# Starting credits for the matmul, bias and store counters, and a new order of the Vector engine's turning work in the pair-interaction kernel

A Trainium2 kernel in raw Bass, reviewed for correctness before it was run.

## The reference

~~~python
import numpy as np
import jax
import jax.numpy as jnp
def _softmax(x, axis=-1):
    return jax.nn.softmax(x, axis=axis)
def _gelu(x):
    return jax.nn.gelu(x, approximate=True)
def _silu(x):
    return jax.nn.silu(x)
def _sigmoid(x):
    return jax.nn.sigmoid(x)
def _layernorm(x, axis=-1, eps=1e-05):
    m = jnp.mean(x, axis=axis, keepdims=True)
    v = jnp.var(x, axis=axis, keepdims=True)
    return (x - m) / jnp.sqrt(v + eps)
def _scatter_add(tgt, idx, src, axis=0):
    return tgt.at[idx].add(src)
def _segment_sum(src, seg, n):
    return jax.ops.segment_sum(src, seg, n)
kernel_name = 'mk_rec_standalone_d1_rec_r8_7e6605'
def setup_inputs(seed: int=0):
    np.random.seed(seed)
    _w = jnp.asarray
    def _rec_inputs():
        import jax
        import jax.numpy as jnp
        _rk = jax.random.key(seed)
        r_emb_inputs = 7.22013e-05 + 1.00017 * jax.random.normal(jax.random.fold_in(_rk, 1), (2048, 16, 256), jnp.float32)
        return r_emb_inputs
    r_emb_inputs = _rec_inputs()
    def _L0_rec_setup():
        import jax, jax.numpy as jnp
        import numpy as np
        NUM_FIELDS = 16
        EMBED = 256
        BATCH = 256
        NUM_PAIRS = NUM_FIELDS * (NUM_FIELDS - 1) // 2
        key = jax.random.key(seed)
        k1, k2, k3 = jax.random.split(key, 3)
        emb_inputs = jax.random.normal(k1, (BATCH, NUM_FIELDS, EMBED), dtype=jnp.float32)
        bound = 1.0 / np.sqrt(NUM_PAIRS)
        weight = jax.random.uniform(k2, (NUM_PAIRS, EMBED, EMBED), dtype=jnp.float32, minval=-bound, maxval=bound)
        bias = jax.random.uniform(k3, (NUM_PAIRS, EMBED), dtype=jnp.float32, minval=-bound, maxval=bound)
        return {'emb_inputs': emb_inputs, 'weight': weight, 'bias': bias}
    _L0_rec_all = _L0_rec_setup()
    _L0_rec_in = {k: v for k, v in _L0_rec_all.items() if k in ('weight', 'bias')}
    del _L0_rec_all
    return {'r_emb_inputs': r_emb_inputs, 'L0_rec_weight': _L0_rec_in['weight'], 'L0_rec_bias': _L0_rec_in['bias']}
def reference(r_emb_inputs, L0_rec_weight, L0_rec_bias):
    import jax
    import jax.numpy as jnp
    def _L0_rec_ref(emb_inputs, weight, bias):
        import jax, jax.numpy as jnp
        import numpy as np
        NUM_FIELDS = 16
        EMBED = 256
        BATCH = 256
        NUM_PAIRS = NUM_FIELDS * (NUM_FIELDS - 1) // 2
        row_idx, col_idx = np.triu_indices(NUM_FIELDS, k=1)
        p = emb_inputs[:, row_idx]
        q = emb_inputs[:, col_idx]
        out = jnp.einsum('bpe,pef->bpf', p, weight) * q + bias
        return out
    y = _L0_rec_ref(r_emb_inputs, L0_rec_weight, L0_rec_bias)
    return y
_drawn_inputs = setup_inputs
def setup_inputs(seed=0):
    import zlib
    import numpy as np
    out = dict(_drawn_inputs(seed))
    spreads = {}
    factors = {}
    for name, (base, spread) in spreads.items():
        noise = np.random.default_rng([zlib.crc32(name.encode()), seed]).standard_normal(out[name].shape)
        drawn = base * np.exp(spread * noise) if base else spread * noise
        out[name] = jnp.asarray(drawn.astype(out[name].dtype))
    for name, factor in factors.items():
        out[name] = (out[name] * factor).astype(out[name].dtype)
    return out
~~~

## The kernel before

This version passed the check below.

~~~python
from contextlib import ExitStack, contextmanager
from typing import NamedTuple
import concourse.bass as bass
from concourse import mybir
F32 = mybir.dt.float32
F32R = mybir.dt.float32r
ALU = mybir.AluOpType
P = 128
FIELDS = 16
EMBED = 256
BATCH = 2048
PAIRS = FIELDS * (FIELDS - 1) // 2
BLOCKS = 2
TILES = BATCH // P // BLOCKS
STEP_TILES = 2
STEPS = TILES // STEP_TILES
CHUNKS = EMBED // P
HI, LO = 0, 1
ROWS = FIELDS - 1
EVEN_GROUPS = (FIELDS - 2) // 2
LAST_K = EVEN_GROUPS
BLOCK_GROUPS = (LAST_K + 1) ** 2
class Group(NamedTuple):
    seq: object
    before: object
    pair: object
    j: object
    width: int
    parity: int
    row: object
    next_i: object
    first: bool
    last: bool
class Walk:
    def __init__(self, eng):
        self.eng = eng
        self.seq = eng.alloc_register("groups_so_far")
        self.before = eng.alloc_register("group_before")
        self.pair = eng.alloc_register("pairs_so_far")
        eng.reg_mov(self.seq, 0)
        eng.reg_mov(self.before, 0)
    def bounded(self, value, high):
        return self.eng.bass.s_assert_within(value, 0, high, skip_runtime_bounds_check_because="the loops' ranges bound it")
    def start_block(self):
        self.eng.reg_mov(self.pair, 0)
    def one(self, group, blk, k, i, g, width, first=False, last=False):
        seq = self.eng.snap(self.bounded(self.eng.snap(self.seq), BLOCKS * BLOCK_GROUPS - 1))
        pair = self.eng.snap(self.bounded(self.eng.snap(self.pair), PAIRS - width))
        j = FIELDS - 1 if width == 1 else self.bounded(2 * k + i + 1 + 2 * g, FIELDS - width)
        before = self.eng.snap(self.before)
        group(Group(seq, before, pair, j, width, i, ROWS * blk + 2 * k + i, 2 * k + i + 1, first, last))
        self.eng.reg_mov(self.before, self.seq)
        self.eng.reg_add(self.seq, self.seq, 1)
        self.eng.reg_add(self.pair, self.pair, width)
    def row_pair(self, blk, k, group):
        if isinstance(k, int) and k == LAST_K:
            self.one(group, blk, k, 0, None, 1, last=True)
            return
        for i in range(2):
            self.one(group, blk, k, i, 0, 2, first=True)
            if not (isinstance(k, int) and k == LAST_K - 1):
                with self.eng.Fori(1, EVEN_GROUPS - k) as g:
                    self.one(group, blk, k, i, g, 2)
            if i == 0:
                self.one(group, blk, k, i, None, 1)
    def block(self, blk, group):
        with self.eng.Fori(0, LAST_K - 1) as k:
            self.row_pair(blk, k, group)
        self.row_pair(blk, LAST_K - 1, group)
        self.row_pair(blk, LAST_K, group)
def interaction_kernel(nc: bass.Bass, x: bass.AP, weight: bass.AP, bias: bass.AP, out: bass.AP):
    assert x.shape == (BATCH, FIELDS, EMBED) and weight.shape == (PAIRS, EMBED, EMBED)
    assert bias.shape == (PAIRS, EMBED) and out.shape == (BATCH, PAIRS, EMBED)
    with ExitStack() as ctx:
        def sbuf(name, shape, dtype):
            return ctx.enter_context(nc.sbuf_tensor(name, shape, dtype))
        def sem(name):
            return ctx.enter_context(nc.semaphore(name))
        rows = sbuf("rows", [P, TILES, FIELDS * EMBED], F32)
        turned = sbuf("turned", [P, 2, TILES, 2, CHUNKS, P], F32R)
        unturned = sbuf("unturned", [P, 2, STEP_TILES, EMBED], F32)
        w_raw = sbuf("w_raw", [P, 2, CHUNKS, EMBED], F32)
        w_split = sbuf("w_split", [P, 2, 2, 2, CHUNKS, EMBED], F32R)
        bias_all = sbuf("bias_all", [P, 2, 2 * EMBED], F32)
        staged = sbuf("staged", [P, STEPS, STEP_TILES, 2 * EMBED], F32)
        identity = sbuf("identity", [P, P], F32)
        slots = ctx.enter_context(nc.psum_tensor("slots", [P, STEPS, STEP_TILES, 2 * EMBED], F32))
        identity_zero = sem("identity_zero")
        identity_ready = sem("identity_ready")
        x_landed = sem("x_landed")
        w_landed = sem("w_landed")
        bias_landed = sem("bias_landed")
        w_hi_ready = sem("w_hi_ready")
        w_lo_ready = sem("w_lo_ready")
        unturned_ready = sem("unturned_ready")
        turned_psum = sem("turned_psum")
        turned_hi = sem("turned_hi")
        turned_lo = sem("turned_lo")
        matmul_done = sem("matmul_done")
        slot_drained = sem("slot_drained")
        bias_added = sem("bias_added")
        stored = [sem(f"stored_{s}") for s in range(STEPS)]
        x_cols = x.rearrange("(t p) n f -> p t (n f)", p=P)
        out_cols = out.rearrange("(t p) n f -> p t (n f)", p=P)
        w_rows = weight.rearrange("n (p c) f -> p n (c f)", c=CHUNKS)
        def step_tiles(s):
            return slice(STEP_TILES * s, STEP_TILES * (s + 1))
        def turning_slot(s):
            return (s + 2) % STEPS
        block = ctx.enter_context(nc.Block())
        @block.sync
        def _(sp):
            def load_fields(blk, m):
                if not (isinstance(m, int) and blk == 0 and m == 0):
                    sp.wait_ge(x_landed, 16 * (FIELDS // 2 * blk + m))
                sp.dma_start(rows[:, :, bass.ds(2 * EMBED * m, 2 * EMBED)],
                             x_cols[:, blk * TILES:(blk + 1) * TILES, bass.ds(2 * EMBED * m, 2 * EMBED)]
                             ).then_inc(x_landed, 16)
            earlier_bias_loads = sp.alloc_register("earlier_bias_loads")
            def load_group(g, start=False):
                sp.reg_mov(earlier_bias_loads, 16 * g.seq)
                if not start:
                    sp.wait_ge(w_lo_ready, g.seq)
                sp.dma_start(w_raw[:, 0:g.width].rearrange("p n c f -> p n (c f)"),
                             w_rows[:, bass.ds(g.pair, g.width), :]).then_inc(w_landed, 16)
                if start:
                    load_fields(0, 0)
                else:
                    sp.wait_ge(bias_added, STEPS * g.before)
                    sp.wait_ge(bias_landed, earlier_bias_loads)
                sp.dma_start(bias_all[:, bass.ds(g.seq % 2, 1), 0:g.width * EMBED],
                             bias[bass.ds(g.pair, g.width), :].rearrange("n f -> (n f)")
                             .unsqueeze(0).partition_broadcast(P)
                             ).then_inc(bias_landed, 16)
            def first_row_group(g):
                start = g.parity == 0 and g.first
                load_group(g, start)
                if g.parity == 0 and g.width == 2:
                    load_fields(0, 1 if start else walk.bounded((g.j + 1) // 2, FIELDS // 2 - 1))
            def row_pair_of_block_0(k):
                def load(g):
                    load_group(g)
                    if g.parity == 1 and g.first:
                        sp.wait_ge(slot_drained, STEPS * g.before)
                        load_fields(1, k - 1)
                walk.row_pair(0, k, load)
            def next_block_group(g):
                load_group(g)
                if g.parity == 0 and g.first:
                    sp.wait_ge(slot_drained, STEPS + STEPS * BLOCK_GROUPS)
                    load_fields(1, LAST_K - 1)
                    load_fields(1, LAST_K)
            walk = Walk(sp)
            walk.start_block()
            walk.row_pair(0, 0, first_row_group)
            with sp.Fori(1, LAST_K - 1) as k:
                row_pair_of_block_0(k)
            row_pair_of_block_0(LAST_K - 1)
            walk.row_pair(0, LAST_K, load_group)
            walk.start_block()
            walk.row_pair(1, 0, next_block_group)
            with sp.Fori(1, LAST_K - 1) as k:
                walk.row_pair(1, k, load_group)
            walk.row_pair(1, LAST_K - 1, load_group)
            walk.row_pair(1, LAST_K, load_group)
        @block.tensor
        def _(pe):
            def turn(row, s, parity):
                pe.wait_ge(unturned_ready, STEPS * row + s + 1)
                for t in range(STEP_TILES):
                    for c in range(CHUNKS):
                        at = P * (CHUNKS * t + c)
                        mm = pe.transpose(slots[:, turning_slot(s), 0, at:at + P],
                                          unturned[:, s % 2, t, c::CHUNKS], identity[:, :])
                mm.then_inc(turned_psum, 1)
            def group(g):
                cols = g.width * EMBED
                pe.wait_ge(w_hi_ready, g.seq + 1)
                pe.wait_ge(w_lo_ready, g.seq + 1)
                weights = w_split[:, bass.ds(g.seq % 2, 1)]
                for s in range(STEPS):
                    pe.wait_ge(slot_drained, STEPS * g.seq + s + 1)
                    turnings = STEPS * (g.row if g.first or g.last else g.row + 1)
                    turnings = turnings + turning_slot(s) + 1 if s < 2 else None
                    if g.first and s >= 2:
                        turnings = STEPS * (g.row + 1) + s - 1
                    if turnings is not None:
                        pe.wait_ge(turned_hi, turnings)
                        pe.wait_ge(turned_lo, turnings)
                    for t in range(STEP_TILES):
                        sums = slots[:, s, t, 0:cols]
                        for c in range(CHUNKS):
                            for part, parts in ((HI, (HI, LO)), (LO, (HI,))):
                                p = turned[:, g.parity, STEP_TILES * s + t, part, c, :]
                                for w in parts:
                                    mm = pe.matmul(sums, p,
                                                   weights[:, :, w, 0:g.width, c, :].rearrange("p o n f -> p (o n) f"),
                                                   start=(c == 0 and part == HI and w == HI),
                                                   stop=(c == CHUNKS - 1 and part == LO))
                    mm.then_inc(matmul_done, 1)
                    if g.first:
                        pe.wait_ge(slot_drained, STEPS * g.seq + s + 3)
                        turn(g.row + 1, s, 1 - g.parity)
            pe.wait_ge(identity_ready, 1)
            walk = Walk(pe)
            with pe.Fori(0, BLOCKS) as blk:
                walk.start_block()
                pe.wait_ge(slot_drained, STEPS + STEPS * BLOCK_GROUPS * blk)
                for s in range(STEPS):
                    turn(ROWS * blk, s, 0)
                walk.block(blk, group)
        @block.scalar
        def _(act):
            def split_turned(row, s, parity):
                act.wait_ge(turned_psum, STEPS * row + s + 1)
                nc.scalar.copy(turned[:, parity, step_tiles(s), HI].rearrange("p t c b -> p t (c b)"),
                               slots[:, turning_slot(s), 0, :].rearrange("p (t e) -> p t e", t=STEP_TILES)
                               ).then_inc(turned_hi, 1)
            def split_weights(seq, done):
                act.wait_ge(w_landed, 16 * (seq + 1))
                act.wait_ge(matmul_done, done)
                nc.scalar.copy(w_split[:, bass.ds(seq % 2, 1), HI].rearrange("p o n c f -> p (o n c f)"),
                               w_raw[:].rearrange("p n c f -> p (n c f)")).then_inc(w_hi_ready, 1)
            def store(blk, g, s):
                act.wait_ge(bias_added, STEPS * g.seq + s + 1)
                act.dma_start(out_cols[:, bass.ds(blk * TILES + STEP_TILES * s, STEP_TILES),
                                       bass.ds(g.pair * EMBED, g.width * EMBED)],
                              staged[:, s, :, 0:g.width * EMBED]).then_inc(stored[s], 16)
            walk = Walk(act)
            with act.Fori(0, BLOCKS) as blk:
                walk.start_block()
                def group(g):
                    if g.first:
                        split_turned(g.row + 1, 0, 1 - g.parity)
                    if not g.last:
                        split_weights(g.seq + 1, STEPS * g.seq)
                    for s in range(STEPS):
                        if g.first and s < STEPS - 1:
                            split_turned(g.row + 1, s + 1, 1 - g.parity)
                        store(blk, g, s)
                for s in range(STEPS):
                    split_turned(ROWS * blk, s, 0)
                split_weights(BLOCK_GROUPS * blk, STEPS * BLOCK_GROUPS * blk)
                walk.block(blk, group)
            for s in range(STEPS):
                act.wait_ge(stored[s], 16 * BLOCKS * BLOCK_GROUPS)
        @block.vector
        def _(dve):
            def fetch(i, s):
                nc.vector.tensor_copy(unturned[:, s % 2], rows[:, step_tiles(s), bass.ds(i * EMBED, EMBED)]
                                      ).then_inc(unturned_ready, 1)
            def split_turned(row, s, parity):
                dve.wait_ge(turned_hi, STEPS * row + s + 1)
                high = turned[:, parity, step_tiles(s), HI].rearrange("p t c b -> p t (c b)")
                nc.vector.tensor_tensor(turned[:, parity, step_tiles(s), LO].rearrange("p t c b -> p t (c b)"),
                                        slots[:, turning_slot(s), 0, :].rearrange("p (t e) -> p t e", t=STEP_TILES),
                                        high.bitcast(F32), ALU.subtract).then_inc(turned_lo, 1)
            def split_weights(seq):
                dve.wait_ge(w_hi_ready, seq + 1)
                half = w_split[:, bass.ds(seq % 2, 1)]
                nc.vector.tensor_tensor(half[:, :, LO].rearrange("p o n c f -> p (o n c f)"),
                                        w_raw[:].rearrange("p n c f -> p (n c f)"),
                                        half[:, :, HI].rearrange("p o n c f -> p (o n c f)").bitcast(F32),
                                        ALU.subtract).then_inc(w_lo_ready, 1)
            nc.vector.memset(staged[:, 0, 0, 0:2], 0.0).then_inc(slot_drained, STEPS)
            walk = Walk(dve)
            with dve.Fori(0, BLOCKS) as blk:
                walk.start_block()
                def group(g):
                    cols = g.width * EMBED
                    if g.first:
                        fetch(g.next_i, 0)
                        fetch(g.next_i, 1)
                    dve.wait_ge(x_landed, 16 * (FIELDS // 2 * blk + (g.j + g.width - 1) // 2 + 1))
                    for s in range(STEPS):
                        dve.wait_ge(matmul_done, STEPS * g.seq + s + 1)
                        dve.wait_ge(stored[s], 16 * g.seq)
                        nc.vector.tensor_tensor(staged[:, s, :, 0:cols], slots[:, s, :, 0:cols],
                                                rows[:, step_tiles(s), bass.ds(g.j * EMBED, cols)],
                                                ALU.mult).then_inc(slot_drained, 1)
                        if g.first and s >= 1:
                            split_turned(g.row + 1, s - 1, 1 - g.parity)
                            if s + 1 < STEPS:
                                fetch(g.next_i, s + 1)
                        if s == 1 and not g.last:
                            split_weights(g.seq + 1)
                    if g.first:
                        split_turned(g.row + 1, STEPS - 1, 1 - g.parity)
                dve.wait_ge(x_landed, 16 * (FIELDS // 2 * blk + 1))
                fetch(0, 0)
                fetch(0, 1)
                for s in range(STEPS):
                    split_turned(ROWS * blk, s, 0)
                    if s + 2 < STEPS:
                        fetch(0, s + 2)
                split_weights(BLOCK_GROUPS * blk)
                walk.block(blk, group)
        @block.gpsimd
        def _(pool):
            nc.gpsimd.memset(identity[:], 0.0).then_inc(identity_zero, 1)
            pool.wait_ge(identity_zero, 1)
            nc.gpsimd.affine_select(out=identity[:], in_=identity[:], compare_op=ALU.not_equal, fill=1.0,
                                    base=0, pattern=[[-1, P]], channel_multiplier=1).then_inc(identity_ready, 1)
            products = [pool.alloc_register(f"products_{n}") for n in range(2)]
            pool.reg_mov(products[0], STEPS + 1)
            def group(g):
                cols = g.width * EMBED
                biases = bias_all[:, bass.ds(g.seq % 2, 1), 0:cols].to_broadcast([P, STEP_TILES, cols])
                pool.wait_ge(bias_landed, 16 * (g.seq + 1))
                for s in range(STEPS):
                    pool.wait_ge(slot_drained, products[s % 2])
                    pool.reg_add(products[(s + 1) % 2], products[s % 2], 1)
                    nc.gpsimd.tensor_tensor(staged[:, s, :, 0:cols], staged[:, s, :, 0:cols], biases,
                                            ALU.add).then_inc(bias_added, 1)
            walk = Walk(pool)
            with pool.Fori(0, BLOCKS) as blk:
                walk.start_block()
                walk.block(blk, group)
def kernel(r_emb_inputs, L0_rec_weight, L0_rec_bias):
    import numpy as np
    import concourse.bacc as bacc
    from concourse.bass_utils import run_bass_kernel_spmd
    nc = bacc.Bacc("TRN2", target_bir_lowering=False, num_devices=1)
    arrays, aps = {}, []
    for name, a in (("x", r_emb_inputs), ("weight", L0_rec_weight), ("bias", L0_rec_bias)):
        a = np.ascontiguousarray(a)
        arrays[name] = a
        aps.append(nc.dram_tensor(name, a.shape, F32, kind="ExternalInput").ap())
    out = nc.dram_tensor("out", (BATCH, PAIRS, EMBED), F32, kind="ExternalOutput").ap()
    interaction_kernel(nc, *aps, out)
    return run_bass_kernel_spmd(nc, [arrays], core_ids=[0]).results[0]["out"]
~~~

## The change

The change gives `matmul_done`, `bias_added` and each `stored[s]` a starting value through small memsets into a new buffer `begun`, as `slot_drained` already had, so that every wait in the group loops has the same form from the first trip on. The credit for `slot_drained` also moves from `staged` to `begun`. In the first group of each row the Vector engine now takes the low half of turned step `s` right after it drains step `s`, and fetches step `s + 2` there, so TensorE gets its turned operand and its free bank one step earlier.

~~~diff
--- before.py
+++ after.py
@@ -82,8 +82,9 @@
         w_raw = sbuf("w_raw", [P, 2, CHUNKS, EMBED], F32)
         w_split = sbuf("w_split", [P, 2, 2, 2, CHUNKS, EMBED], F32R)
         bias_all = sbuf("bias_all", [P, 2, 2 * EMBED], F32)
         staged = sbuf("staged", [P, STEPS, STEP_TILES, 2 * EMBED], F32)
+        begun = sbuf("begun", [P, 3 + STEPS, 2], F32)
         identity = sbuf("identity", [P, P], F32)
         slots = ctx.enter_context(nc.psum_tensor("slots", [P, STEPS, STEP_TILES, 2 * EMBED], F32))
         identity_zero = sem("identity_zero")
         identity_ready = sem("identity_ready")
@@ -125,9 +126,9 @@
                              w_rows[:, bass.ds(g.pair, g.width), :]).then_inc(w_landed, 16)
                 if start:
                     load_fields(0, 0)
                 else:
-                    sp.wait_ge(bias_added, STEPS * g.before)
+                    sp.wait_ge(bias_added, STEPS + STEPS * g.before)
                     sp.wait_ge(bias_landed, earlier_bias_loads)
                 sp.dma_start(bias_all[:, bass.ds(g.seq % 2, 1), 0:g.width * EMBED],
                              bias[bass.ds(g.pair, g.width), :].rearrange("n f -> (n f)")
                              .unsqueeze(0).partition_broadcast(P)
@@ -221,9 +222,9 @@
                 act.wait_ge(matmul_done, done)
                 nc.scalar.copy(w_split[:, bass.ds(seq % 2, 1), HI].rearrange("p o n c f -> p (o n c f)"),
                                w_raw[:].rearrange("p n c f -> p (n c f)")).then_inc(w_hi_ready, 1)
             def store(blk, g, s):
-                act.wait_ge(bias_added, STEPS * g.seq + s + 1)
+                act.wait_ge(bias_added, STEPS + STEPS * g.seq + s + 1)
                 act.dma_start(out_cols[:, bass.ds(blk * TILES + STEP_TILES * s, STEP_TILES),
                                        bass.ds(g.pair * EMBED, g.width * EMBED)],
                               staged[:, s, :, 0:g.width * EMBED]).then_inc(stored[s], 16)
             walk = Walk(act)
@@ -232,19 +233,19 @@
                 def group(g):
                     if g.first:
                         split_turned(g.row + 1, 0, 1 - g.parity)
                     if not g.last:
-                        split_weights(g.seq + 1, STEPS * g.seq)
+                        split_weights(g.seq + 1, STEPS + STEPS * g.seq)
                     for s in range(STEPS):
                         if g.first and s < STEPS - 1:
                             split_turned(g.row + 1, s + 1, 1 - g.parity)
                         store(blk, g, s)
                 for s in range(STEPS):
                     split_turned(ROWS * blk, s, 0)
-                split_weights(BLOCK_GROUPS * blk, STEPS * BLOCK_GROUPS * blk)
+                split_weights(BLOCK_GROUPS * blk, STEPS + STEPS * BLOCK_GROUPS * blk)
                 walk.block(blk, group)
             for s in range(STEPS):
-                act.wait_ge(stored[s], 16 * BLOCKS * BLOCK_GROUPS)
+                act.wait_ge(stored[s], 16 + 16 * BLOCKS * BLOCK_GROUPS)
         @block.vector
         def _(dve):
             def fetch(i, s):
                 nc.vector.tensor_copy(unturned[:, s % 2], rows[:, step_tiles(s), bass.ds(i * EMBED, EMBED)]
@@ -261,9 +262,12 @@
                 nc.vector.tensor_tensor(half[:, :, LO].rearrange("p o n c f -> p (o n c f)"),
                                         w_raw[:].rearrange("p n c f -> p (n c f)"),
                                         half[:, :, HI].rearrange("p o n c f -> p (o n c f)").bitcast(F32),
                                         ALU.subtract).then_inc(w_lo_ready, 1)
-            nc.vector.memset(staged[:, 0, 0, 0:2], 0.0).then_inc(slot_drained, STEPS)
+            for n, count in enumerate((slot_drained, matmul_done, bias_added)):
+                nc.vector.memset(begun[:, n], 0.0).then_inc(count, STEPS)
+            for s in range(STEPS):
+                nc.vector.memset(begun[:, 3 + s], 0.0).then_inc(stored[s], 16)
             walk = Walk(dve)
             with dve.Fori(0, BLOCKS) as blk:
                 walk.start_block()
                 def group(g):
@@ -272,21 +276,19 @@
                         fetch(g.next_i, 0)
                         fetch(g.next_i, 1)
                     dve.wait_ge(x_landed, 16 * (FIELDS // 2 * blk + (g.j + g.width - 1) // 2 + 1))
                     for s in range(STEPS):
-                        dve.wait_ge(matmul_done, STEPS * g.seq + s + 1)
-                        dve.wait_ge(stored[s], 16 * g.seq)
+                        dve.wait_ge(matmul_done, STEPS + STEPS * g.seq + s + 1)
+                        dve.wait_ge(stored[s], 16 + 16 * g.seq)
                         nc.vector.tensor_tensor(staged[:, s, :, 0:cols], slots[:, s, :, 0:cols],
                                                 rows[:, step_tiles(s), bass.ds(g.j * EMBED, cols)],
                                                 ALU.mult).then_inc(slot_drained, 1)
-                        if g.first and s >= 1:
-                            split_turned(g.row + 1, s - 1, 1 - g.parity)
-                            if s + 1 < STEPS:
-                                fetch(g.next_i, s + 1)
+                        if g.first:
+                            split_turned(g.row + 1, s, 1 - g.parity)
+                            if s + 2 < STEPS:
+                                fetch(g.next_i, s + 2)
                         if s == 1 and not g.last:
                             split_weights(g.seq + 1)
-                    if g.first:
-                        split_turned(g.row + 1, STEPS - 1, 1 - g.parity)
                 dve.wait_ge(x_landed, 16 * (FIELDS // 2 * blk + 1))
                 fetch(0, 0)
                 fetch(0, 1)
                 for s in range(STEPS):
~~~

## The check

The check is the build for the chip, then a run in the instruction-level simulator with its race detector on. The run must end, and the outputs must be finite and agree with the reference within bounds. The ways it can end:

A. it passes
B. a data race: two accesses to the same memory (SBUF, PSUM or DRAM) that nothing orders, a PSUM bank conflict among them
C. a semaphore race: a wait that different increments can meet, or an increment or clear that is not ordered with a wait and can change what the wait sees
D. deadlock or hang: instructions wait on each other for ever, whether the build finds the cycle, the simulator stops, or the run times out
E. NaN or inf turns up in an output or on the way
F. wrong values: finite, but they differ from the reference by more than the check allows
G. a read of memory that was never written or still holds another tile's data, or an access out of bounds
H. the build refuses the kernel: no space, an operand or instruction that the hardware rules do not allow, or a check of the builder such as low-precision accumulation
I. the chip stops the program with an error

## The review, before the run

Constants: STEPS = 4, BLOCK_GROUPS = 64 (15+13+…+1), BLOCKS = 2, hence 128 groups.

**Counts against waits.**
- `matmul_done` is 4 + 4·seq + s + 1 after step `s`. DVE waits for exactly that. ACT waits for `STEPS + STEPS * g.seq`, which means groups up to seq−1 are done, and the half it rewrites was last read by group seq−1. The block-start wait is 4 or 260, and 260 is the total after block 0.
- `bias_added`: SP waits for `STEPS + STEPS * g.before`, which means groups up to seq−2 are added, the last users of that `bias_all` half. `store` waits for 4 + 4·seq + s + 1.
- `stored[s]`: DVE waits for 16 + 16·seq. The final ACT wait is 16 + 2048 = 2064, exactly the total.
- `slot_drained` keeps its credit of 4, so `products[0]` = 5 and the PE waits still fit. No wait on a changed counter was left on the old base.

**Semaphores with two producers.** This is the least trusted place: `matmul_done`, `bias_added` and `stored[s]` are now raised by DVE and by another agent.
- `matmul_done`: ACT's first `split_weights` waits for 4, which only the memset can give. PE waits for `w_hi_ready` from that copy before its first matmul, so PE's increments follow the credit.
- `bias_added`: Pool's first add waits for `slot_drained` ≥ 5, raised by a DVE multiply behind all seven memsets in program order. SP's wait for 4 at seq 1 is met by the memset alone.
- `stored[s]`: DVE waits for its own 16 before the drain that leads through Pool to the first ACT store. One store per `s` is in flight, because the next drain waits for it.
- The Trainium skill's DMA page advises a dedicated semaphore that is 0 at first DMA use. `stored[s]` departs from that, which leaves some risk of refusal or a race report, although the values are deterministic.

**Deadlock in the new DVE order.** At step `s`, `split_turned(g.row + 1, s, ...)` needs ACT's copy of turn `s`, which needs PE's turn `s`.
- PE issues it after matmul `s`, once `slot_drained` ≥ 4·seq + s + 3. For s = 0, 1 that is the previous group; for s = 2, 3 it is drain 0 and drain 1 of this group, both already issued.
- `unturned` steps 0 and 1 are fetched at group start; steps 2 and 3 at DVE steps 0 and 1.
- PE's matmul 2 and 3 need low halves 0 and 1, now made at DVE steps 0 and 1.
- ACT's turn 1 copy sits behind `split_weights(seq + 1)`. That needs `w_landed`, gated by `w_lo_ready` ≥ seq + 1 from the previous group. Turn 2 sits behind `store(0)`, which needs only drain 0 and its bias add. No cycle.
- At block 1, SP's wait for `slot_drained` ≥ 260 is already met before group 64.

**Reused buffers.**
- `fetch(g.next_i, s + 2)` overwrites `unturned[s % 2]` after DVE waited for `turned_hi` of step `s`, so PE has finished reading it.
- Turn `s` uses bank 0 of slot (s+2)%4. PE rewrites slots 2 and 3 after `turned_hi` and `turned_lo` +1 and +2; slots 0 and 1 wait for +3 and +4 in the next group.
- DVE's drain and low-half reads touch slots that PE and ACT are not using then.
- Fetches from `rows` move earlier, which only helps the block-1 field loads.
- `turned` by parity: PE order puts old matmuls before the turn.

**Space and reads.** `begun` takes 56 bytes; the per-partition total is 209,464 of about 212,992. It is never read, its memsets are disjoint, and `staged` loses a stray write.

**Numerics.** The arithmetic and accumulation flags are unchanged.

Chances: A 80, B 3, C 7, D 3, E 0.5, F 1, G 1, H 4, I 0.5.

Forecast: A

## The result

The version passed the check.

## An earlier try

An earlier version of this change failed with a data race:

~~~text
RaceCondition: Single-core race (core 0)
WRITE(staged) without proper synchronization with prior op WRITE(staged) which is DVE instruction #1, but this WRITE is only synchronized with DVE instructions through #0.
Prior Instruction I-3188 : DVE Memset out=[dt.float32@staged_set:[[4096, 128], [1, 2]]] mode=Const constant=0  update:S[slot_drained]+=4
Current Instruction I-3189 : DVE Memset out=[dt.float32@staged_set:[[4096, 128], [1, 2]]] mode=Const constant=0  update:S[matmul_done]+=4
~~~

From that version to this one:

~~~diff
--- before.py
+++ after.py
@@ -83,6 +83,7 @@
         w_split = sbuf("w_split", [P, 2, 2, 2, CHUNKS, EMBED], F32R)
         bias_all = sbuf("bias_all", [P, 2, 2 * EMBED], F32)
         staged = sbuf("staged", [P, STEPS, STEP_TILES, 2 * EMBED], F32)
+        begun = sbuf("begun", [P, 3 + STEPS, 2], F32)
         identity = sbuf("identity", [P, P], F32)
         slots = ctx.enter_context(nc.psum_tensor("slots", [P, STEPS, STEP_TILES, 2 * EMBED], F32))
         identity_zero = sem("identity_zero")
@@ -262,10 +263,10 @@
                                         w_raw[:].rearrange("p n c f -> p (n c f)"),
                                         half[:, :, HI].rearrange("p o n c f -> p (o n c f)").bitcast(F32),
                                         ALU.subtract).then_inc(w_lo_ready, 1)
-            for count in (slot_drained, matmul_done, bias_added):
-                nc.vector.memset(staged[:, 0, 0, 0:2], 0.0).then_inc(count, STEPS)
+            for n, count in enumerate((slot_drained, matmul_done, bias_added)):
+                nc.vector.memset(begun[:, n], 0.0).then_inc(count, STEPS)
             for s in range(STEPS):
-                nc.vector.memset(staged[:, 0, 0, 0:2], 0.0).then_inc(stored[s], 16)
+                nc.vector.memset(begun[:, 3 + s], 0.0).then_inc(stored[s], 16)
             walk = Walk(dve)
             with dve.Fori(0, BLOCKS) as blk:
                 walk.start_block()
~~~

## Which parts matter

Each of these was run through the same check:

- the change without its part at lines 129 to 129 (from `sp.wait_ge(bias_added, STEPS * g.before)`) of the kernel before: failed with a data race ("RaceCondition: Single-core race (core 0) / WRITE(bias_all) without proper synchronization with prior op READ(bias_all) which is Pool instruction #10, but this WRITE is only synchronized with Pool instructions through #7. The current op is SDMA packets on HWDGE queue of SP (qSPDynamicHW) engines 0,1,2,3,4,5,6,7,8,9,10,11,12,13,14,15 (#8 on engine 0). / Prior Instruction I-4000 :  PL TensorTensor out=[dt.float32@staged_set+1024:[[4096, 128], [1, 1024]]] in=[dt.float32@staged_set+1024:[[4096, 128], [1, 1024]], dt.float32@bias_all_set:R[Pool_tmp_3996][[1024,")
- the change without its part at lines 265 to 265 (from `nc.vector.memset(staged[:, 0, 0, 0:2], 0.0).then_inc(slot_drained, STE`) of the kernel before: deadlocked ("DeadlockException: Deadlock detected! / simulate(): machine quiescent with 7 timeline(s) still parked — deadlock: /   core 0 I-1279: parked on SemWait { wait: SyncWait { sync_type: semaphore, id: 105, ant_name: Some("w_hi_ready"), wait_mode: sem_ge_reg, wait_value: None, wait_reg: Some("PE_tmp_1276") }, receive_overhead_ns: 12 }")
- the change without its part at lines 276 to 288 (from `dve.wait_ge(matmul_done, STEPS * g.seq + s + 1)`) of the kernel before: read memory that it had not written, or went out of bounds ("RuntimeError: Attempt to read data for psum tensor slots (id: 1) accessed memory that's partially uninitialized")

## Why

The change passed, and four failing variants show which parts carry it.

**The memsets' target.** The earlier try sent all the starting credits to the same bytes, `nc.vector.memset(staged[:, 0, 0, 0:2], 0.0)`. The detector refused the second: `DVE instruction #1, but this WRITE is only synchronized with DVE instructions through #0`. Order in the Vector engine's program was not accepted as order between two writes. The final version writes `begun[:, n]` and `begun[:, 3 + s]`, seven disjoint slices that nothing reads or rewrites, so no ordering is needed. It differs from the failed try only in this.

**The credits must exist.** With line 265 as before, only `slot_drained` gets a credit.
- On ACT, the first `split_weights` waits for `matmul_done` ≥ 4 ahead of the copy that raises `w_hi_ready`.
- On PE, `pe.wait_ge(w_hi_ready, g.seq + 1)` stands before the first matmul, and only matmuls would then raise `matmul_done`.

ACT and PE therefore wait for each other. The deadlock report shows the wait on `w_hi_ready`.

**Every wait must move with its credit.** With the Vector hunk as before, group 0, step 0 waits for `matmul_done` ≥ 1, which the credit of 4 already meets. The drain can then read `slots` before any matmul. The simulator reported memory `partially uninitialized`. That fits the code: the block's opening turns write only tile 0 of each slot, and the drain reads both tiles. The report does not name the trip.

With line 129 as before, SP waits for `STEPS * g.before`. At group 2 `before` is 1, so the wait is 4 and the credit alone meets it. Group 0 may still be reading the same half of `bias_all`. The run raced in that way: `WRITE(bias_all)` against a Pool read.

With the shift, 4 + 4·before counts all adds through group seq−2. Likewise 16 + 16·seq on `stored[s]` means that the previous store of that step has landed.

**Two sources for one semaphore.** ACT's first weight copy needs the credit on `matmul_done`, and PE's first matmul needs that copy. Pool's first add needs a drain that DVE issues after its memsets. An ACT store comes after that drain and add, and the drain itself waits for `stored[s]` ≥ 16. The credits therefore come first, and the passing run reported no semaphore race.

**The new order of `split_turned`.** PE's turn `s` waits for `slot_drained` ≥ 4·seq + s + 3. For steps 2 and 3 that asks for drains 0 and 1 of the same group, which DVE issues before the new waits. Fetches 2 and 3 are issued at DVE steps 0 and 1. `fetch(g.next_i, s + 2)` follows the wait on `turned_hi` for step `s`, so PE has already read the half of `unturned` being replaced.

**Not settled.** No run isolates the new order: the variant with the Vector hunk as before also kept its old waits and failed first on those. The shifts in `store`, in the two ACT weight waits and in the final wait of 16 + 2048 were not left out separately (not run). Whether the reordering saves time is also not run.

## On a chip

The Trainium skill's page "DMA: Bandwidth & Descriptors" says that a DMA semaphore must be 0 at first DMA use, but the code sets each `stored[s]` to 16 with a Vector memset before its first store. The skill's page "Trainium Kernel Development and Optimization" also gives compute semaphores an increment of 1, while these memsets add 4 and 16. The simulator accepted both; no run shown says what a chip does with them.

## The review in hindsight

The forecast was right. The deciding step was the list of counts: each of the three newly credited counters was given its credit and followed through every wait, ending in "No wait on a changed counter was left on the old base." The variants that left one part on the old base failed.

The argument that ACT's first `split_weights` "waits for 4, which only the memset can give" is the same dependence that deadlocked when the credits were left out.

That the memsets into `begun` are disjoint got only a clause, yet it is exactly what separates this version from the raced try. The clause was correct. The doubt over `stored[s]` starting above zero was named and priced fairly; the simulator raised nothing there.

## What to carry to other kernels

When a semaphore gets a starting credit, list every wait on it in every engine and work out the count each one now needs. A wait left on the old base can be met too early, and a shifted wait without its credit can hang. Give each crediting instruction its own scratch bytes, because the race detector did not take the Vector engine's program order as order between two writes. Where a credited semaphore also counts DMA completions, check the rule that it be 0 at first DMA use.
